# A change to a kernel

A Trainium2 kernel in Tile. Each change is traced through the code before it is run; then its result is given, and at the end why.

## The inputs

From the reference program:

~~~python
kernel_name = 'mk_prb_d1_jaxref_r4_ea2a1b'
~~~

The reference program's inputs, by name, type and shape:

~~~text
L0_attn_u: float32 [1, 2048, 1024]
L0_attn_Lambda_ri: float32 [64, 2]
L0_attn_p_ri: float32 [64, 2]
L0_attn_q_ri: float32 [64, 2]
L0_attn_Vc_ri: float32 [64, 64, 2]
L0_attn_Ct_ri: float32 [1, 64, 2]
L0_attn_Bp: float32 [64, 1]
L0_attn_D: float32 [1]
L0_attn_log_step: float32 [1]
L0_ffn_gate_Wq: int32 [2752, 512]
L0_ffn_up_Wq: int32 [2752, 512]
L0_ffn_down_Wq: int32 [1024, 1376]
L0_ffn_gate_scale: float32 [2752, 16]
L0_ffn_gate_zero: float32 [2752, 16]
L0_ffn_up_scale: float32 [2752, 16]
L0_ffn_up_zero: float32 [2752, 16]
L0_ffn_down_scale: float32 [1024, 43]
L0_ffn_down_zero: float32 [1024, 43]
~~~

## The kernel

This version passes the check below.

~~~python
import numpy as np
import concourse.bass as bass
from concourse import mybir
F16 = mybir.dt.float16
F32 = mybir.dt.float32
I32 = mybir.dt.int32
AF = mybir.ActivationFunctionType
ALU = mybir.AluOpType
PSUM = bass.MemoryType.PSUM
DRAM = bass.MemoryType.DRAM
P = 128
T = 2048
H = 1024
INTER = 2752
NPAIR = 10
NJ = 21
N_GRAN = 2 * NJ + 1 + 2 * NPAIR + 2
G_MIX = 2 * NJ
G_WD = G_MIX + 1
S4_AT = 8
N0, N1 = 50, 4
BEHIND = {4: 14, 8: (1, 1, 4)}
WD_AT = (4, 5, 6, 7, 12, 13, 14, 15, 16, 17)
XS_AT = range(10, 16)
XS_ORDER = (0, 1, 3, 4, 5, 7)
G_WP = G_WD + 2 * NPAIR
XS = 64.0
WS = 1024.0
HS = 4.0
KS = 64.0
EPS = 1e-5
OFF = np.array([64 * b + 2 * (31 - r) + n for b in range(2) for n in range(2) for r in range(32)])
PROD = {1: (0, 3), 2: (1, 1), 3: (6, 0), 4: (3, 6), 5: (2, 2), 6: (5, 5), 7: (4, 4)}
GROUPS = [(0, 4), (4, 7), (7, 10)]
class Engine:
    def __init__(self, tc, engine):
        self.tc, self.engine, self.pin = tc, engine, False
    def __getattr__(self, name):
        method = getattr(self.engine, name)
        def issue(*args, **kw):
            ins = method(*args, **kw)
            return self.tc.keep_in_program_order(ins) if self.pin else ins
        return issue
def build(nc, tc, x, xp, raw_d, sz_d, par_d, vct_d, tab_d, csrow_d, out):
    from contextlib import ExitStack
    es = ExitStack()
    with es:
        pool = lambda name, **k: es.enter_context(tc.tile_pool(name=name, **k))
        dr = pool("dr", bufs=1, space=DRAM)
        cst = pool("cst", bufs=1)
        u8 = pool("u8", bufs=14)
        hp_ = pool("h", bufs=10)
        hfp = pool("hf", bufs=3)
        psp = pool("ps", bufs=8, space=PSUM)
        XSP = [[dr.tile([P, 2, 4, 512], F16, name=f"XSP{c}{f}") for f in range(4)] for c in range(2)]
        HSP = [dr.tile([7, P, NPAIR, 1024], F16, name=f"HSP{c}") for c in range(2)]
        HPL = [dr.tile([P, 2, 3, 512], F16, name=f"HPL{c}") for c in range(2)]
        WDN = dr.tile([7, P, NPAIR, 1024], F16, name="WDN")
        WPN = dr.tile([P, 2, 2048], F16, name="WPN")
        KP = dr.tile([2, 1280], F16, name="KP")
        def htile(name):
            return hp_.tile([P, 512], F32, tag="h", name=name)
        def bank(name):
            return psp.tile([P, 512], F32, tag="ps", name=name)
        V, A = Engine(tc, nc.vector), Engine(tc, nc.scalar)
        SP, G, PE = Engine(tc, nc.sync), nc.gpsimd, nc.tensor
        warm = cst.tile([P, 1], F32, name="warm")
        G.memset(warm, 0.0)
        A.activation(warm, warm, AF.Silu)
        mhalf = cst.tile([P, 1], F32, name="mhalf")
        G.memset(mhalf, -0.5)
        xf = {}
        def xtile(cp, f):
            if (cp, f) not in xf:
                xf[cp, f] = u8.tile([P, 2, 4, 512], F16, tag="u8", name=f"x{cp}_{f}")
            return xf[cp, f]
        def split(dst, src):
            A.copy(dst[:, 0], src)
            V.tensor_tensor(dst[:, 1], src, dst[:, 0], ALU.subtract)
        def to_xt(cp, f, s, src):
            SP.dma_start_transpose(
                xtile(cp, f).rearrange("p a b c -> p (a b) c")[:, :, s * P : (s + 1) * P],
                src.rearrange("p a b -> p (a b)"),
            )
        def piece(name):
            return hfp.tile([P, 2, 2, 512], F16, tag="hf", name=name)
        xin = {}
        def fetch(*ts):
            for t in ts:
                xin[t] = u8.tile([P, 2048], F32, tag="u8", name=f"n{t}")
                SP.dma_start(xin[t][:, 0:1024], xp[t * P : (t + 1) * P, :])
        rs, los = {}, {}
        def norm_stat(t):
            st = cst.tile([P, 2, 6], F32, tag="st", bufs=3, name=f"st{t}")
            for i in range(2):
                V.bn_stats(st[:, i, :], xin[t][:, 512 * i : 512 * i + 512])
            mv = cst.tile([P, 2], F32, tag="mv", bufs=3, name=f"mv{t}")
            V.bn_aggr(mv, st)
            r = rs[t] = cst.tile([P, 2], F32, tag="rs", bufs=3, name=f"rs{t}")
            G.tensor_scalar(r[:, 0:1], mv[:, 1:2], EPS, XS**-2, ALU.add, ALU.mult)
            G.tensor_tensor(r[:, 0:1], r[:, 0:1], mhalf, ALU.pow)
            G.tensor_scalar(r[:, 1:2], mv[:, 0:1], r[:, 0:1], -1.0, ALU.mult, ALU.mult)
        def halves(t):
            pc = xin[t][:, 1024:2048].bitcast(F16).rearrange("p (a b c) -> p a b c", a=2, b=2)
            return xin[t][:, 0:1024].rearrange("p (a b) -> p a b", a=2), pc
        def norm_hi(t):
            xv, pc = halves(t)
            A.activation(xv, xv, AF.Identity, bias=rs[t][:, 1:2], scale=rs[t][:, 0:1])
            A.copy(pc[:, :, 0], xv)
        def norm_lo(t):
            xv, pc = halves(t)
            los[t] = V.tensor_tensor(pc[:, :, 1], xv, pc[:, :, 0], ALU.subtract)
            cp, c, s = t // 8, t // 4 % 2, t % 4
            for i in range(2):
                to_xt(cp, (3, 1, 7, 0)[2 * c + i], s, pc[:, i])
        def norm(t):
            norm_stat(t)
            norm_hi(t)
            norm_lo(t)
        def combine(cp, half):
            ks = slice(2 * half, 2 * half + 2)
            hl = lambda f: [xtile(cp, f)[:, i, ks, :] for i in range(2)]
            a, c = (piece(f"{n}{cp}{half}").rearrange("p a b c -> p (a b c)").bitcast(F32)
                    .rearrange("p (a b) -> p a b", a=2) for n in ("ta", "tc"))
            def put(f, src):
                d = hl(f)
                A.copy(d[0], src)
                los[cp, half, f] = V.tensor_tensor(d[1], src, d[0], ALU.subtract)
            (h11, l11), (h12, l12), (h21, l21), (h22, l22) = (hl(f) for f in (3, 7, 1, 0))
            V.tensor_tensor(a, h12, h11, ALU.subtract)
            V.tensor_tensor(a, a, l12, ALU.add)
            V.tensor_tensor(a, a, l11, ALU.subtract)
            put(2, a)
            V.tensor_tensor(a, h22, a, ALU.subtract)
            V.tensor_tensor(a, a, l22, ALU.add)
            put(5, a)
            V.tensor_tensor(c, h21, a, ALU.subtract)
            V.tensor_tensor(c, c, l21, ALU.add)
            put(6, c)
            V.tensor_tensor(a, a, h11, ALU.subtract)
            V.tensor_tensor(a, a, l11, ALU.subtract)
            put(4, a)
        ea = ExitStack()
        with ea:
            poola = lambda name, **k: ea.enter_context(tc.tile_pool(name=name, **k))
            wfp = poola("wf", bufs=4)
            natp = poola("nat", bufs=2)
            dqp = poola("dq", bufs=2)
            rawt = {}
            def load_raw(gi):
                raw = dqp.tile([P, 16, 32], I32, tag="raw", name=f"raw{gi}")
                ld = SP if gi < 4 or gi == G_MIX else G
                ld.dma_start(raw, raw_d[gi].rearrange("p (a b) -> p a b", a=16))
                sz = dqp.tile([P, 2, 16], F32, tag="sz", bufs=4, name=f"sz{gi}")
                ld.dma_start(sz, sz_d[gi])
                return raw, sz
            def unpack(gi):
                raw, sz = load_raw(gi) if gi not in rawt else rawt.pop(gi)
                w = dqp.tile([P, 7, 256], F32, tag="w", bufs=2, name=f"w{gi}")
                wv = w.rearrange("p a b -> p (a b)")[:, 0:1024]
                q = wv.bitcast(I32).rearrange("p (a b c) -> p a b c", a=16, b=2)
                V.tensor_scalar(q[:, :, 0, :], raw, 4, 15, ALU.logical_shift_right, ALU.bitwise_and)
                V.tensor_scalar(q[:, :, 1, :], raw, 15, None, ALU.bitwise_and)
                return w, sz
            def scale_v(w, sz):
                w3 = w.rearrange("p a b -> p (a b)")[:, 0:1024].rearrange("p (a b) -> p a b", a=16)
                bc = lambda k: sz[:, k].unsqueeze(2).to_broadcast([P, 16, 64])
                V.tensor_tensor(w3, w3.bitcast(I32), bc(1), ALU.subtract)
                V.scalar_tensor_tensor(w3, w3, WS, bc(0), ALU.mult, ALU.mult)
            def scale_a(gi, w, sz):
                wv = w.rearrange("p a b -> p (a b)")
                sc = dqp.tile([P, 2, 16], F32, tag="sc", name=f"sc{gi}")
                G.tensor_scalar(sc[:, 0], sz[:, 0], WS, None, ALU.mult)
                G.tensor_tensor(sz[:, 1], sz[:, 1], sc[:, 0], ALU.mult)
                G.tensor_scalar(sc[:, 1], sz[:, 1], -1.0, None, ALU.mult)
                for g in range(16):
                    A.activation(
                        wv[:, 64 * g : 64 * g + 64], wv[:, 64 * g : 64 * g + 64].bitcast(I32), AF.Identity,
                        bias=sc[:, 1, g : g + 1], scale=sc[:, 0, g : g + 1],
                    )
            def dequant(gi, on_act=True):
                w, sz = unpack(gi)
                if on_act:
                    scale_a(gi, w, sz)
                else:
                    scale_v(w, sz)
                return w
            def factors(gi, w, b_side):
                op = ALU.subtract if b_side else ALU.add
                V.tensor_tensor(w[:, 4], w[:, 0], w[:, 2], ALU.subtract)
                V.tensor_tensor(w[:, 2], w[:, 2], w[:, 3], op)
                if b_side:
                    V.tensor_tensor(w[:, 5], w[:, 0], w[:, 2], ALU.subtract)
                else:
                    V.tensor_tensor(w[:, 5], w[:, 2], w[:, 0], ALU.subtract)
                V.tensor_tensor(w[:, 6], w[:, 1], w[:, 5], ALU.subtract)
                nat = natp.tile([P, 7, 2, 256], F16, tag="nat", name=f"nat{gi}")
                split(nat.rearrange("p f a b -> p a f b"), w)
                return nat
            def plain_hi(gi, w):
                nat = natp.tile([P, 2, 1024], F16, tag="nat", name=f"natp{gi}")
                A.copy(nat[:, 0], w.rearrange("p a b -> p (a b)")[:, :1024])
                return nat
            def plain_lo(nat, w):
                V.tensor_tensor(nat[:, 1], w.rearrange("p a b -> p (a b)")[:, :1024], nat[:, 0], ALU.subtract)
            def plain_t(gi, nat):
                wf = wtile(gi)
                last[0] = SP.dma_start_transpose(wf[:, 0:16, :], nat.rearrange("p a b -> p (a b)"))
                return wf
            def mix_t(nat):
                for i in range(2):
                    SP.dma_start_transpose(wtile(i)[:, 16:24, :], nat[:, i])
            wft = {}
            def wtile(gi):
                if gi not in wft:
                    wft[gi] = wfp.tile([P, 28, P], F16, tag="wf", name=f"wf{gi}")
                return wft[gi]
            last = [None]
            def keep_x(cp, f):
                with tc.issue_after(last[0].ins):
                    SP.dma_start(XSP[cp][f], xf[cp, (3, 1, 7, 0)[f]])
            def load_w(j):
                r = []
                for gi in (2 * j, 2 * j + 1):
                    if gi in BEHIND:
                        with tc.issue_after(los[BEHIND[gi]].ins):
                            w, sz = unpack(gi)
                        scale_a(gi, w, sz)
                    else:
                        w = dequant(gi)
                    nat = factors(gi, w, False)
                    wf = wtile(gi)
                    last[0] = SP.dma_start_transpose(wf, nat.rearrange("p a b c -> p (a b c)"))
                    r.append(wf)
                return r
            def load_wd(p):
                for kq in range(2):
                    gi = G_WD + 2 * p + kq
                    nat = factors(gi, dequant(gi), True)
                    SP.dma_start(
                        WDN[:, :, p, 512 * kq : 512 * kq + 512].rearrange("f p c -> p f c"),
                        nat.rearrange("p f a b -> p f (a b)"),
                    )
            def load_wp(i):
                gi = G_WP + i
                w = dequant(gi)
                nat = plain_hi(gi, w)
                plain_lo(nat, w)
                SP.dma_start(WPN[:, i, :], nat.rearrange("p a b -> p (a b)"))
            PASS = ((0, 0), (0, 1), (1, 0))
            def plain(ps, w, cp, c, by_tile=False):
                xt = [xtile(cp, f) for f in ((3, 1), (7, 0))[c]]
                for ts in [slice(s * P, s * P + P) for s in range(4)] if by_tile else [slice(0, 512)]:
                    if by_tile and ts.start:
                        idle(N1)
                    for k in range(8):
                        for n, (wi, xi) in enumerate(PASS):
                            PE.matmul(ps[:, ts], w(k, wi), xt[k // 4][:, xi, k % 4, ts],
                                      start=(k == 0 and n == 0), stop=(k == 7 and n == 2))
            def mix(cp, c, by_tile=False):
                ps = bank(f"mix{cp}{c}")
                plain(ps, lambda k, wi: wtile(wi)[:, 16 + k, :], cp, c, by_tile)
                return ps
            def mix_h(cp, c, ps):
                hi = slice(64, 128)
                sa = htile(f"msa{cp}{c}")
                A.activation(sa[hi], ps[0:64], AF.Silu, scale=1.0 / (XS * WS))
                V.scalar_tensor_tensor(sa[hi], ps[hi], HS / (XS * WS), sa[hi], ALU.mult, ALU.mult)
                pc = htile(f"mpc{cp}{c}").bitcast(F16).rearrange("p (a b) -> p a b", a=2)
                A.copy(pc[hi, 0], sa[hi])
                V.tensor_tensor(pc[hi, 1], sa[hi], pc[hi, 0], ALU.subtract)
                SP.dma_start(HPL[cp][0:64, c, 2, :], pc[hi, 0])
                SP.dma_start(HPL[cp][64:128, c, 2, :], pc[hi, 1])
            slots = {}
            def gate_up(j, cp, wf):
                def prod(i, ps, start, stop):
                    fa, fb = PROD[i]
                    xt = xtile(cp, fb)
                    for kt in range(4):
                        for n, (wi, xi) in enumerate(PASS):
                            PE.matmul(
                                ps, wf[kt // 2][:, 4 * fa + 2 * wi + kt % 2, :], xt[:, xi, kt, :],
                                start=(start and kt == 0 and n == 0), stop=(stop and kt == 3 and n == 2),
                                skip_group_check=not start,
                            )
                nm = f"{j}_{cp}"
                isc = 1.0 / (XS * WS)
                bA, bB = bank("A" + nm), bank("B" + nm)
                prod(1, bA, True, True)
                u2 = htile("u2_" + nm)
                A.copy(u2, bA)
                prod(6, bB, True, True)
                V.tensor_tensor(u2, bB, u2, ALU.add)
                prod(2, bA, False, True)
                sa = htile("sa_" + nm)
                A.activation(sa, bA, AF.Silu, scale=isc)
                bC = bank("C" + nm)
                prod(7, bC, True, True)
                u3 = htile("u3_" + nm)
                V.tensor_tensor(u3, bC, u2, ALU.add)
                bD = bank("D" + nm)
                prod(5, bD, True, True)
                hb = htile("hb_" + nm)
                V.tensor_tensor(hb, bD, u3, ALU.add)
                prod(4, bC, False, True)
                ha = htile("ha_" + nm)
                V.tensor_tensor(ha, bC, u2, ALU.add)
                V.scalar_tensor_tensor(ha, ha, HS * isc, sa, ALU.mult, ALU.mult)
                prod(3, bD, False, True)
                V.tensor_tensor(u2, bD, u2, ALU.add)
                A.activation(u2, u2, AF.Silu, scale=isc)
                V.scalar_tensor_tensor(hb, hb, HS * isc, u2, ALU.mult, ALU.mult)
                finish_h(j, cp, ha, hb)
            def gate_up_plain(j, cp, c, wf):
                nm = f"{j}_{cp}{c}"
                isc = 1.0 / (XS * WS)
                bg, bu = bank("g" + nm), bank("u" + nm)
                for m, ps in ((0, bg), (1, bu)):
                    plain(ps, lambda k, wi: wf[k % 4 // 2][:, 8 * wi + 4 * m + k // 4 * 2 + k % 2, :], cp, c)
                h = htile("h_" + nm)
                A.activation(h, bg, AF.Silu, scale=isc)
                V.scalar_tensor_tensor(h, bu, HS * isc, h, ALU.mult, ALU.mult)
                return h
            def finish_h(j, cp, ha, hb):
                nm = f"{j}_{cp}"
                if j == NJ - 1:
                    pc = piece("hpl" + nm)
                    split(pc[:, 0], ha)
                    split(pc[:, 1], hb)
                    SP.dma_start(HPL[cp][:, :, 0:2, :], pc)
                    return
                if j % 2 == 0:
                    slots[cp] = (ha, hb)
                    return
                s0, s2 = slots.pop(cp)
                s1, s3 = ha, hb
                pr = j // 2
                def emit(f0, srcs):
                    pc = piece(f"hf{nm}_{f0}")
                    for i, s in enumerate(srcs):
                        split(pc[:, i], s)
                    n = len(srcs)
                    SP.dma_start(
                        HSP[cp][f0 : f0 + n, :, pr, :].rearrange("f p c -> p f c"),
                        pc[:, :n].rearrange("p f a b -> p f (a b)"),
                    )
                emit(0, (s0, s1))
                s4 = htile("s4_" + nm)
                V.tensor_tensor(s4, s0, s2, ALU.subtract)
                V.tensor_tensor(s2, s2, s3, ALU.add)
                V.tensor_tensor(s0, s2, s0, ALU.subtract)
                V.tensor_tensor(s1, s1, s0, ALU.subtract)
                emit(5, (s0, s1))
                emit(2, (s2, s3))
                emit(4, (s4,))
            s4p = cst.tile([P, 208], F32, name="s4p")
            sm, wx, cf, tmp = s4p[:, 0:32], s4p[:, 32:36], s4p[:, 36:44], s4p[:, 44:46]
            sv = s4p[:, 48:112].rearrange("p (a b) -> p a b", a=8)
            w12 = s4p[:, 112:208].rearrange("p (a b) -> p a b", a=12)
            sgn, ebase = sm[:, 26:27], sm[:, 27:28]
            def s4_coefficients():
                vct = dqp.tile([P, 512], F32, tag="raw", name="s4v")
                SP.dma_start(sm[:, 0:28], par_d)
                SP.dma_start(vct[0:64, 0:257], vct_d)
                G.tensor_scalar(sm[:, 30:31], sm[:, 25:26], -1.0, None, ALU.mult)
                G.tensor_tensor(sm[:, 31:32], ebase, sm[:, 30:31], ALU.pow)
                G.tensor_scalar(sm[:, 28:29], sm[:, 31:32], 2.0, None, ALU.mult)
                G.tensor_scalar(sm[:, 29:31], sm[:, 16:18], -1.0, None, ALU.mult)
                pb = bank("s4b")
                PE.matmul(pb[:, 0:1], vct[0:64, 0:128], vct[0:64, 256:257], start=True, stop=True)
                PE.matmul(pb[:, 1:2], vct[0:64, 128:256], vct[0:64, 256:257], start=True, stop=True)
                V.tensor_tensor(wx[:, 0:1], pb[:, 0:1], sgn, ALU.mult)
                V.tensor_tensor(wx[:, 1:2], sm[:, 22:23], sgn, ALU.mult)
                V.tensor_copy(wx[:, 2:3], pb[:, 1:2])
                V.tensor_copy(wx[:, 3:4], sm[:, 23:24])
                for a in range(2):
                    ur, ui = sm[:, 18 + 2 * a : 19 + 2 * a], sm[:, 19 + 2 * a : 20 + 2 * a]
                    V.tensor_scalar(tmp, wx[:, 2:4], ui, None, ALU.mult)
                    V.scalar_tensor_tensor(cf[:, 2 * a : 2 * a + 2], wx[:, 0:2], ur, tmp, ALU.mult, ALU.add)
                    V.tensor_scalar(tmp, wx[:, 0:2], ui, None, ALU.mult)
                    V.scalar_tensor_tensor(cf[:, 4 + 2 * a : 6 + 2 * a], wx[:, 2:4], ur, tmp, ALU.mult, ALU.subtract)
            def s4_cauchy(qt):
                work = natp.tile([P, 4, 256], F32, tag="nat", name=f"s4n{qt}")
                cs, sn, di, d2 = (work[:, i] for i in range(4))
                SP.dma_start(cs, csrow_d[0, 256 * qt : 256 * qt + 256].partition_broadcast(P))
                SP.dma_start(sn, csrow_d[1, 256 * qt : 256 * qt + 256].partition_broadcast(P))
                V.tensor_scalar(sn, sn, sm[:, 28:29], None, ALU.mult)
                V.scalar_tensor_tensor(di, cs, sm[:, 30:31], sn, ALU.mult, ALU.add)
                V.tensor_scalar(cs, cs, sm[:, 29:30], None, ALU.mult)
                V.tensor_tensor(d2, di, di, ALU.mult)
                V.tensor_tensor(sn, cs, cs, ALU.mult)
                V.tensor_tensor(d2, d2, sn, ALU.add)
                V.reciprocal(d2, d2)
                V.tensor_tensor(sn[0:64], cs[0:64], d2[0:64], ALU.mult)
                V.scalar_tensor_tensor(sn[64:128], di[64:128], -1.0, d2[64:128], ALU.mult, ALU.mult)
                rr = sn.rearrange("p (a b) -> p b a", b=8)
                ps = bank(f"s4s{qt}")
                rows = slice(32 * qt, 32 * qt + 32)
                for l1 in range(8):
                    PE.matmul(ps[rows, 8 * l1 : 8 * l1 + 8], rr[:, l1, :], cf, start=True, stop=True)
                V.tensor_copy(s4p[rows, 48:112], ps[rows, 0:64])
            def s4_kernel():
                big = dqp.tile([P, 1280], F32, tag="w", name="s4a")
                tab, tab2, z = big[:, 0:512], big[:, 512:784], big[:, 784:1168]
                SP.dma_start(tab, tab_d[0])
                SP.dma_start(tab2[0:8], tab_d[1, 0:8, 0:272])
                co, si = sm[:, 0:8], sm[:, 8:16]
                S = lambda i: sv[:, :, i]
                W = lambda i: w12[:, i, :]
                tt = V.tensor_tensor
                M, AD, SB = ALU.mult, ALU.add, ALU.subtract
                tt(W(0), S(1), S(2), M)
                tt(W(2), S(5), S(6), M)
                tt(W(0), W(0), W(2), SB)
                tt(W(1), S(1), S(6), M)
                tt(W(2), S(5), S(2), M)
                tt(W(1), W(1), W(2), AD)
                tt(W(0), W(0), co, M)
                tt(W(1), W(1), co, M)
                tt(W(3), S(3), co, M)
                V.tensor_scalar(W(3), W(3), 1.0, None, AD)
                tt(W(4), S(7), co, M)
                tt(W(5), W(3), W(3), M)
                tt(W(2), W(4), W(4), M)
                tt(W(5), W(5), W(2), AD)
                V.reciprocal(W(5), W(5))
                tt(W(6), W(0), W(3), M)
                tt(W(2), W(1), W(4), M)
                tt(W(6), W(6), W(2), AD)
                tt(W(6), W(6), W(5), M)
                tt(W(6), S(0), W(6), SB)
                tt(W(7), W(1), W(3), M)
                tt(W(2), W(0), W(4), M)
                tt(W(7), W(7), W(2), SB)
                tt(W(7), W(7), W(5), M)
                tt(W(7), S(4), W(7), SB)
                tt(W(8), W(6), co, M)
                tt(W(2), W(7), si, M)
                tt(W(8), W(8), W(2), SB)
                tt(W(9), W(7), co, M)
                tt(W(2), W(6), si, M)
                tt(W(9), W(9), W(2), AD)
                py = bank("s4y")
                pk = py[0:8, 256:384]
                PE.matmul(py[0:8, 0:256], W(8), tab[:, 0:256], start=True, stop=False)
                PE.matmul(py[0:8, 0:256], W(9), tab[:, 256:512], start=False, stop=True)
                tc_, ts_ = tab2[0:8, 0:128], tab2[0:8, 128:256]
                yr, yi = py[0:8, 0:128], py[0:8, 128:256]
                zt = z[0:8, 256:384]
                tt(z[0:8, 0:128], yr, tc_, M)
                tt(zt, yi, ts_, M)
                tt(z[0:8, 0:128], z[0:8, 0:128], zt, SB)
                tt(z[0:8, 128:256], yr, ts_, M)
                tt(zt, yi, tc_, M)
                tt(z[0:8, 128:256], z[0:8, 128:256], zt, AD)
                PE.matmul(pk, tab2[0:8, 256:264], z[0:8, 0:128], start=True, stop=False)
                PE.matmul(pk, tab2[0:8, 264:272], z[0:8, 128:256], start=False, stop=True)
                k = z[:, 256:384]
                V.tensor_copy(k[0:8], pk)
                V.scalar_tensor_tensor(k[0:1, 0:1], sm[0:1, 24:25], KS, k[0:1, 0:1], M, AD)
                kh = cst.tile([8, 2, P], F16, tag="s4kh", name="s4kh")
                split(kh, k[0:8])
                zr = cst.tile([2, P], F16, tag="s4zr", name="s4zr")
                G.memset(zr, 0.0)
                SP.dma_start(KP[:, 0:128], zr)
                SP.dma_start(KP[:, 128:1152].rearrange("a (b c) -> b a c", b=8), kh)
            zero = cst.tile([P, 512], F16, name="zero")
            V.memset(zero, 0.0)
            pz = bank("zero")
            def idle(n):
                for _ in range(n):
                    PE.matmul(pz, zero[:, 0:P], zero, start=True, stop=True)
            idle(N0)
            V.pin = A.pin = SP.pin = True
            fetch(0)
            rawt[G_MIX] = load_raw(G_MIX)
            fetch(1, 2)
            rawt[0] = load_raw(0)
            fetch(3)
            norm_stat(0)
            wq, sq = unpack(G_MIX)
            rawt[1] = load_raw(1)
            fetch(4)
            norm_hi(0)
            scale_v(wq, sq)
            norm_stat(1)
            natm = plain_hi(G_MIX, wq)
            norm_lo(0)
            plain_lo(natm, wq)
            mix_t(natm)
            norm_hi(1)
            w0, s0 = unpack(0)
            norm_stat(2)
            norm_lo(1)
            fetch(5)
            rawt[2] = load_raw(2)
            norm_hi(2)
            w1, s1 = unpack(1)
            norm_stat(3)
            scale_v(w0, s0)
            norm_lo(2)
            rawt[3] = load_raw(3)
            fetch(6)
            norm_hi(3)
            scale_v(w1, s1)
            nat0 = plain_hi(0, w0)
            norm_lo(3)
            plain_lo(nat0, w0)
            wt = {0: [plain_t(0, nat0)]}
            fetch(7)
            nat1 = plain_hi(1, w1)
            norm_stat(4)
            plain_lo(nat1, w1)
            wt[0].append(plain_t(1, nat1))
            fetch(8)
            pm = mix(0, 0, by_tile=True)
            norm_hi(4)
            norm_stat(5)
            norm_hi(5)
            norm_lo(4)
            norm_stat(6)
            norm_hi(6)
            norm_lo(5)
            fetch(9)
            norm_stat(7)
            norm_hi(7)
            norm_lo(6)
            w2, s2 = unpack(2)
            scale_a(2, w2, s2)
            norm_lo(7)
            fetch(10, 11)
            w3, s3 = unpack(3)
            nat2 = plain_hi(2, w2)
            scale_v(w3, s3)
            plain_lo(nat2, w2)
            wt[1] = [plain_t(2, nat2)]
            nat3 = plain_hi(3, w3)
            plain_lo(nat3, w3)
            wt[1].append(plain_t(3, nat3))
            norm_stat(8)
            V.pin = A.pin = SP.pin = False
            fetch(12)
            mix_h(0, 0, pm)
            def norms(i0, i1):
                for i in range(i0, i1):
                    if i > 8:
                        norm_stat(i)
                    norm_hi(i)
                    norm_lo(i)
                    if i + 5 < 16:
                        fetch(i + 5)
            h0a = gate_up_plain(0, 0, 0, wt[0])
            mix_h(0, 1, mix(0, 1))
            finish_h(0, 0, h0a, gate_up_plain(0, 0, 1, wt[0]))
            norms(8, 12)
            norms(12, 16)
            h1a = gate_up_plain(1, 0, 0, wt[1])
            finish_h(1, 0, h1a, gate_up_plain(1, 0, 1, wt[1]))
            combine(0, 0)
            mix_h(1, 0, mix(1, 0))
            h0b = gate_up_plain(0, 1, 0, wt[0])
            keep_x(0, 2)
            combine(0, 1)
            mix_h(1, 1, mix(1, 1))
            finish_h(0, 1, h0b, gate_up_plain(0, 1, 1, wt[0]))
            wt[2] = load_w(2)
            wt[3] = load_w(3)
            keep_x(1, 2)
            combine(1, 0)
            combine(1, 1)
            h1b = gate_up_plain(1, 1, 0, wt[1])
            finish_h(1, 1, h1b, gate_up_plain(1, 1, 1, wt[1]))
            gate_up(2, 0, wt[2])
            gate_up(3, 0, wt[3])
            for j in range(2, NJ):
                if 3 <= j < NJ - 1:
                    wt[j + 1] = load_w(j + 1)
                if j > 3:
                    gate_up(j, 0, wt[j])
                if j in WD_AT:
                    load_wd(WD_AT.index(j))
                gate_up(j, 1, wt[j])
                if j == NJ - 2:
                    load_wp(0)
                    load_wp(1)
                if j in XS_AT:
                    keep_x(*divmod(XS_ORDER[j - XS_AT[0]], 4))
                if j == S4_AT:
                    s4_coefficients()
                elif S4_AT < j < S4_AT + 5:
                    s4_cauchy(j - S4_AT - 1)
                elif j == S4_AT + 5:
                    s4_kernel()
        bp = pool("b", bufs=1)
        band = bp.tile([P, 2, 1024], F16, name="band")
        for b in range(2):
            for n in range(2):
                p0 = 64 * b + 32 * n
                base = KP[:, 128 - 64 * b - 62 - n :]
                src = bass.AP(base.tensor, base.offset, [[2, 32], [base.ap[0][0], 2], [1, 1024]])
                SP.dma_start(band[p0 : p0 + 32], src)
        wp = bp.tile([P, 2, 2, 1024], F16, name="wp")
        SP.dma_start_transpose(
            wp.rearrange("p a b (c d) -> p (a b c) d", d=P), WPN.rearrange("p a b -> p (a b)")
        )
        osc = 1.0 / (HS * WS)
        def add_split(dst, srcs, op):
            (h0, l0), (h1, l1) = srcs
            n = dst.shape[2]
            t = htile("t")[:, 0:n]
            V.tensor_tensor(t, h0, h1, op)
            V.tensor_tensor(t, t, l0, ALU.add)
            V.tensor_tensor(t, t, l1, op)
            V.tensor_copy(dst[:, 0], t)
            V.tensor_tensor(dst[:, 1], t, dst[:, 0], ALU.subtract)
        diff = bp.tile([P, 2, 768], F16, name="diff")
        for d0, a0, b0 in ((0, 128, 384), (384, 640, 384)):
            a, b = ([band[:, i, c : c + 384] for i in range(2)] for c in (a0, b0))
            add_split(diff[:, :, d0 : d0 + 384], (a, b), ALU.subtract)
        def load_conv(cp):
            hpl = bp.tile([P, 2, 3, 512], F16, tag="hpl", bufs=1, name=f"hpl{cp}")
            SP.dma_start(hpl, HPL[cp])
            xc = []
            for c in range(2):
                for kh in range(2):
                    xt = bp.tile([P, 2, 4, 512], F16, tag="xc", bufs=4, name=f"xc{cp}{c}{kh}")
                    SP.dma_start(xt, XSP[cp][2 * c + kh])
                    xc.append(xt)
            for c in range(2):
                xs = hfp.tile([P, 2, 2, 512], F16, tag="hf", name=f"xs{cp}{c}")
                for k in range(2):
                    a, b = ([xc[2 * c][:, i, m, :] for i in range(2)] for m in (k, k + 2))
                    add_split(xs[:, :, k, :], (a, b), ALU.add)
                xc.append(xs)
            return hpl, xc
        def load_factor(cp, i):
            fa, fb = PROD[i]
            wd, hh = [], []
            for g0, g1 in GROUPS:
                n = g1 - g0
                w = u8.tile([P, n, 2, 2, 256], F16, tag="u8", name=f"wd{cp}_{i}_{g0}")
                SP.dma_start_transpose(
                    w.rearrange("p n a b (c d) -> p (n a b c) d", d=P),
                    WDN[fb, :, g0:g1, :].rearrange("p n c -> p (n c)"),
                )
                wd.append(w)
                h = u8.tile([P, n, 2, 512], F16, tag="u8", name=f"hd{cp}_{i}_{g0}")
                SP.dma_start(h.rearrange("p n a b -> p n (a b)"), HSP[cp][fa, :, g0:g1, :])
                hh.append(h)
            return wd, hh
        PASS = ((0, 0), (0, 1), (1, 0))
        SEQ = (1, 2, 6, 7, 4, 5, 3)
        REST = {2: (0, 0), 4: (1, 0), 5: (1, 1), 3: (0, 1)}
        def product(ps, wd, hh, q, stop):
            for gi, (g0, g1) in enumerate(GROUPS):
                for n in range(g1 - g0):
                    for k, (hi, wi) in enumerate(PASS):
                        PE.matmul(
                            ps.rearrange("p (a b) -> p a b", a=2),
                            hh[gi][:, n, hi, q * P : (q + 1) * P], wd[gi][:, n, :, wi, :],
                            start=(g0 + n == 0 and k == 0), stop=(stop and g1 == NPAIR and n == g1 - g0 - 1 and k == 2),
                        )
        def rest(ps, hpl, xc, c, hh, q):
            again = (c, hh) == REST[5]
            ts = slice(q * P, (q + 1) * P)
            cols = slice(512 * hh, 512 * hh + 512)
            for hi, wi in PASS:
                PE.matmul(ps, hpl[:, c, hi, ts], wp[:, 0, wi, cols], start=False, stop=False, skip_group_check=again)
            PE.matmul(ps, hpl[:, c, 2, ts], wp[:, 1, 0, cols], start=False, stop=False, skip_group_check=again)
            PE.matmul(ps, hpl[0:64, c, 2, ts], wp[0:64, 1, 1, cols], start=False, stop=False, skip_group_check=again)
            if hh:
                xt = xc[2 * c]
                for k in range(2):
                    for xi, bi in PASS:
                        PE.matmul(ps[:, 0:256], xt[:, xi, k + 2, ts], diff[:, bi, P - P * k : P - P * k + 256],
                                  start=False, stop=False, skip_group_check=again)
                for k in range(2):
                    for xi, bi in PASS:
                        PE.matmul(ps[:, 256:512], xt[:, xi, k, ts], diff[:, bi, 512 - P * k : 768 - P * k],
                                  start=False, stop=False, skip_group_check=again)
            xt = xc[2 * c + hh]
            for k in range(4):
                for n, (xi, bi) in enumerate(PASS):
                    PE.matmul(ps[:, P * k : 512], xt[:, xi, k, ts], band[:, bi, 0 : 512 - P * k],
                              start=False, stop=(k == 3 and n == 2), skip_group_check=again)
        def common(xs, name, q):
            pc = bank(name)
            for k in range(2):
                for n, (xi, bi) in enumerate(PASS):
                    PE.matmul(pc[:, 0:256], xs[:, xi, k, q * P : (q + 1) * P], band[:, bi, 512 - P * k : 768 - P * k],
                              start=(k == 0 and n == 0), stop=(k == 1 and n == 2))
            return pc
        def finish(ps, u, cp, c, hh, q, pc=None):
            t0 = 1024 * cp + 512 * c + P * q
            cols = slice(512 * hh, 512 * hh + 512)
            o = htile(f"o{cp}{c}{hh}{q}")
            SP.dma_start(o, x[t0 : t0 + P, cols])
            if hh:
                uv = u.rearrange("p (a b) -> p a b", a=2)
                V.tensor_tensor(uv, uv, pc[:, 0:256].unsqueeze(1).to_broadcast([P, 2, 256]), ALU.add)
            V.scalar_tensor_tensor(o, ps, osc, o, ALU.mult, ALU.add)
            V.scalar_tensor_tensor(o, u, osc, o, ALU.mult, ALU.add)
            SP.dma_start(out[t0 : t0 + P, cols], o)
        for cp in range(2):
            u2, u3 = {}, {}
            hpl = xc = None
            for i in SEQ:
                wd, hh = load_factor(cp, i)
                if i == 1:
                    hpl, xc = load_conv(cp)
                banks = {}
                for q in range(4):
                    ps = banks[q] = bank(f"o{cp}_{i}_{q}")
                    product(ps, wd, hh, q, i not in REST or i == 5)
                    if i in REST and i != 5:
                        rest(ps, hpl, xc, *REST[i], q)
                    if i == 1:
                        u2[q] = htile(f"v2_{cp}{q}")
                        A.copy(u2[q], ps)
                    elif i == 2:
                        finish(ps, u2[q], cp, 0, 0, q)
                    elif i == 6:
                        V.tensor_tensor(u2[q], ps, u2[q], ALU.add)
                    elif i == 7:
                        u3[q] = htile(f"v3_{cp}{q}")
                        V.tensor_tensor(u3[q], ps, u2[q], ALU.add)
                    elif i == 4:
                        finish(ps, u3[q], cp, 1, 0, q)
                    elif i == 5:
                        V.tensor_tensor(u2[q], ps, u2[q], ALU.add)
                    else:
                        finish(ps, u2[q], cp, 0, 1, q, common(xc[4], f"c{cp}0{q}", q))
                if i == 5:
                    for q in range(4):
                        rest(banks[q], hpl, xc, *REST[5], q)
                        finish(banks[q], u3[q], cp, 1, 1, q, common(xc[5], f"c{cp}1{q}", q))
def _blocks(a):
    n = a.shape[1] // P
    return a.reshape(a.shape[0], n, P)[:, :, OFF].reshape(a.shape[0], n * P)
def _packed(w):
    return w.reshape(w.shape[0], -1, 32)[:, :, ::-1]
def _granules(i):
    gq, uq, dq = (_packed(i[f"L0_ffn_{n}_Wq"]) for n in ("gate", "up", "down"))
    par = {n: (i[f"L0_ffn_{n}_scale"], i[f"L0_ffn_{n}_zero"]) for n in ("gate", "up", "down")}
    raw = np.empty((N_GRAN, P, 512), np.int32)
    sz = np.empty((N_GRAN, P, 2, 16), np.float32)
    def rows(n, q, r, kh, kq):
        g = slice(8 * kh + 4 * kq, 8 * kh + 4 * kq + 4)
        return q[r][:, g].reshape(P, 128), [a[r][:, g] for a in par[n]]
    for j in range(NJ):
        r = P * j + OFF
        for kq in range(2):
            b = [rows(n, q, r, kh, kq) for n, q in (("gate", gq), ("up", uq)) for kh in range(2)]
            raw[2 * j + kq] = np.concatenate([v[0] for v in b], 1)
            for k in range(2):
                sz[2 * j + kq, :, k] = np.concatenate([v[1][k] for v in b], 1)
    r = P * NJ + OFF[:64]
    raw[G_MIX] = np.concatenate([gq[r], uq[r]]).reshape(P, 512)
    for k in range(2):
        sz[G_MIX, :, k] = np.concatenate([par["gate"][k][r], par["up"][k][r]])
    for p in range(NPAIR):
        for kq in range(2):
            for s, (odd, hh) in enumerate(((1, 1), (1, 0), (0, 1), (0, 0))):
                for m in range(2):
                    r = P * (4 * hh + 2 * kq + m) + np.arange(P)
                    g = slice(4 * p + 2 * odd, 4 * p + 2 * odd + 2)
                    gi, c = G_WD + 2 * p + kq, 2 * s + m
                    raw[gi, :, 64 * c : 64 * c + 64] = dq[r][:, g].reshape(P, 64)
                    for k in range(2):
                        sz[gi, :, k, 2 * c : 2 * c + 2] = par["down"][k][r][:, g]
    for t, g in enumerate(((40, 41), (42, 42))):
        g = list(g)
        for hb in range(8):
            r = P * hb + np.arange(P)
            raw[G_WP + t, :, 64 * hb : 64 * hb + 64] = dq[r][:, g].reshape(P, 64)
            for k in range(2):
                sz[G_WP + t, :, k, 2 * hb : 2 * hb + 2] = par["down"][k][r][:, g]
    return raw, sz
def _tables():
    l = np.arange(H)
    csrow = np.stack([np.cos(np.pi * l / H), np.sin(np.pi * l / H)])
    a = np.arange(P)
    th = 2 * np.pi * np.outer(a, a) / P
    c, s = np.cos(th), np.sin(th)
    tab = np.zeros((2, P, 512))
    tab[0] = np.concatenate([c, s, -s, c], 1)
    tw = 2 * np.pi * np.outer(np.arange(8), a) / H
    d8 = 2 * np.pi * np.outer(np.arange(8), np.arange(8)) / 8
    tab[1, :8, :272] = np.concatenate(
        [np.cos(tw), np.sin(tw), np.cos(d8) * KS / H, -np.sin(d8) * KS / H], 1)
    small = np.zeros((P, 18))
    phi = np.pi * (np.arange(8)[None] + 8 * a[:, None]) / H
    small[:, 0:8], small[:, 8:16] = np.cos(phi), np.sin(phi)
    small[:64, 16], small[64:, 16] = 1, -1
    small[:, 17] = np.e
    return [v.astype(np.float32) for v in (csrow, tab, small)]
def kernel(**inputs):
    import concourse.bacc as _bacc
    import concourse.tile as _tile
    from concourse.bass_utils import run_bass_kernel_spmd as _run
    i = {k: np.asarray(v) for k, v in inputs.items()}
    x = i["L0_attn_u"].reshape(T, H)
    lam, p, q, vc = (i[f"L0_attn_{n}_ri"] for n in ("Lambda", "p", "q", "Vc"))
    ct = i["L0_attn_Ct_ri"].reshape(64, 2)
    both = lambda a: np.concatenate([a, a])
    raw, sz = _granules(i)
    csrow, tab, small = _tables()
    vr, vi = vc[..., 0].T, vc[..., 1].T
    wvec = np.stack([np.concatenate([p[:, 0], p[:, 1]]), np.concatenate([p[:, 1], p[:, 0]])], 1)
    dls = np.broadcast_to(np.concatenate([i["L0_attn_D"], i["L0_attn_log_step"]]), (P, 2))
    arrays = {
        "x": x,
        "xp": _blocks(x),
        "raw": raw,
        "sz": sz,
        "par": np.concatenate([small[:, 0:16], both(lam), both(np.concatenate([ct, q], 1)), wvec, dls, small[:, 16:18]], 1),
        "vct": np.concatenate([vr, vi, vi, vr, i["L0_attn_Bp"]], 1),
        "tab": tab,
        "csrow": csrow,
    }
    arrays = {k: np.ascontiguousarray(v) for k, v in arrays.items()}
    nc = _bacc.Bacc("TRN2", target_bir_lowering=False, num_devices=1)
    args = [
        nc.dram_tensor(f"in_{k}", a.shape, mybir.dt.from_np(a.dtype), kind="ExternalInput").ap()
        for k, a in arrays.items()
    ]
    out = nc.dram_tensor("out", (T, H), F32, kind="ExternalOutput").ap()
    with _tile.TileContext(nc, schedule_with_timeline_sim=True) as tc:
        build(nc, tc, *args, out)
    r = _run(nc, [{f"in_{k}": a for k, a in arrays.items()}], core_ids=[0])
    return r.results[0]["out"].reshape(1, T, H)
~~~

## The check

Each version is built for the chip and then run in the instruction-level simulator with its race detector on. The run must end, and the outputs must be finite and agree with the reference within bounds. A version can fail by a data race, a semaphore race, a deadlock, NaN or inf, wrong values, a read of memory that it has not written, or a refusal by the build. The simulator fills memory that was never written with NaN and refuses most reads of bytes that still belong to an earlier tile. Tile gives a tile its slot at its first write; tiles of one tag take their slots in the order in which the code first writes them, while other ready work may be reordered; a deadlock over slots is found when the kernel is built.

## Change 1, to the kernel above

~~~diff
--- before.py
+++ after.py
@@ -19,7 +19,7 @@
 G_WD = G_MIX + 1
 S4_AT = 8
 N0, N1 = 50, 4
-BEHIND = {4: 14, 8: (1, 1, 4)}
+BEHIND = {8: (1, 0, 4)}
 WD_AT = (4, 5, 6, 7, 12, 13, 14, 15, 16, 17)
 XS_AT = range(10, 16)
 XS_ORDER = (0, 1, 3, 4, 5, 7)
@@ -541,22 +541,24 @@
             V.pin = A.pin = SP.pin = False
             fetch(12)
             mix_h(0, 0, pm)
-            def norms(i0, i1):
+            nxt = [13]
+            def norms(i0, i1, ahead=5):
                 for i in range(i0, i1):
                     if i > 8:
                         norm_stat(i)
                     norm_hi(i)
                     norm_lo(i)
-                    if i + 5 < 16:
-                        fetch(i + 5)
+                    while nxt[0] <= min(i + ahead, 15):
+                        fetch(nxt[0])
+                        nxt[0] += 1
             h0a = gate_up_plain(0, 0, 0, wt[0])
             mix_h(0, 1, mix(0, 1))
             finish_h(0, 0, h0a, gate_up_plain(0, 0, 1, wt[0]))
             norms(8, 12)
+            h1a = gate_up_plain(1, 0, 0, wt[1])
+            combine(0, 0)
             norms(12, 16)
-            h1a = gate_up_plain(1, 0, 0, wt[1])
             finish_h(1, 0, h1a, gate_up_plain(1, 0, 1, wt[1]))
-            combine(0, 0)
             mix_h(1, 0, mix(1, 0))
             h0b = gate_up_plain(0, 1, 0, wt[0])
             keep_x(0, 2)
~~~

### Trace

1. The diff, in order.
 - `BEHIND` loses key 4 and key 8 now names `(1, 0, 4)`: it alters which `los` entry granule 8's unpack is issued after.
 - `norms` gets `ahead=5` and a counter `nxt = [13]`: it issues the fetches of n13 to n15, tag `u8`.
 - `h1a = gate_up_plain(1, 0, 0, wt[1])` and `combine(0, 0)` now stand between `norms(8, 12)` and `norms(12, 16)`. This touches tags `u8`, `hf`, `h` and two PSUM banks. No shape changes.

2. `BEHIND`. Granule 8 is loaded by `load_w(4)`, at loop trip j=3. `los[1, 0, 4]` is set by the last `put(4, a)` of `combine(1, 0)`, before the loop, so the key exists. Granule 4 now takes `dequant(gi)`, whose `unpack` and `scale_a` are the same two calls without the extra edge. `raw4` and its scales are written by `load_raw` before being read. This closes.

3. The fetch counter. At i=8, `min(13, 15)` fetches n13. At i=9 comes n14, at i=10 n15, and at i=11 nothing, since `nxt` is 16. In the second call nothing is left either. `fetch(12)` stands before, so n0 to n15 are each fetched once, and before their `norm_stat`. The old order of these fetches is kept.

4. Does `combine(0, 0)` read finished bytes? It reads halves of x0_3, x0_7, x0_1, x0_0, written by `norm_lo(0)` to `norm_lo(7)`, all earlier in the code. Tile orders these reads after the transposes. The temporaries `ta00` and `tc00` are two of three `hf` slots and end with `put(4, a)`. No emit piece of `finish_h(1, 0, ...)` precedes them now. This closes.

5. Slots of tag `u8`: 14. The tenants are the 16 tiles n0 to n15 and the tiles from `xtile`. Order of first writes from n12 on, by the code:
 - `norm_lo(8)`: cp=1, c=0, so x1_3 and x1_1;
 - n13, n14, n15;
 - `combine(0, 0)`: `put` of 2, 5, 6, 4, so x0_2, x0_5, x0_6, x0_4;
 - `norm_lo(12)`: `c = 12 // 4 % 2` = 1, so f is 7 and then 0: x1_7, x1_0.

 Before the change x1_7 and x1_0 came ahead of the four combine tiles.

6. Count after x0_4 has its slot. n0 to n11 can be gone, as t=8 to 11 only needs x1_3 and x1_1. Held are x0_3, x0_1, x0_7, x0_0 (4), x0_2, x0_5, x0_6, x0_4 (4), x1_3, x1_1 (2), and n12 to n15 (4). That is 14 of 14.

7. Can one of n12 to n15 leave first? For each, `to_xt(cp, (3, 1, 7, 0)[2 * c + i], s, pc[:, i])` reads its own slot and writes x1_7 for i=0, x1_0 for i=1. A release needs both transposes, hence both destination slots. None of the four can leave while x1_0 has no slot.

8. Can an x0 tile leave? x0_7 is not among the second members of `PROD`; its readers are `mix(0, 1)`, the cp=0, c=1 plain products, both cp=0 combines and `keep_x(0, 2)`. If the scheduler moves these ahead, one slot frees, and x1_7 takes it. x1_0 still needs another one.

9. The other seven x0 tiles are all read by `gate_up(j, 0, ...)` through j=20 (`fb` covers 3, 1, 0, 6, 2, 5, 4). Those products need new `wf` tiles from four slots, held by wf0 to wf3. wf0 leaves only after `gate_up_plain(0, 1, 1, wt[0])`, whose `plain` reads x1_7 and x1_0. x1_3 and x1_1 are likewise needed by the cp=1 products through the loop. So no reordering yields the sixteenth slot: x1_0 waits for a release that itself waits for x1_0.

10. Is the passing order free of this? With x1_7 and x1_0 before `combine(0, 0)`, the count at x1_0 is x0 (4) + x1 (4) + n12 to n15 (4) = 12, so the transposes run and n12 to n15 leave before the combine tiles fill the pool. The new order inverts exactly this.

11. Remaining place: `h1a` uses banks `g` and `u` and one `h` tile, with `wt[1]` already written; it holds nothing in `u8` beyond its readers. No race appears there, as Tile supplies the semaphores.

12. Forecast: the slot cycle of steps 6 to 9 is met on every schedule and is found when the kernel is built, before any value is computed. The expected failure is a deadlock over `u8` slots.

Verdict before the run: it deadlocks (chance of passing: 4 in 100).

### Result

The version deadlocked.

~~~text
DeadlockException: Deadlock detected!
Tile x1_0_795 (needed by I-796, InstDmaTransposeAnt from kernel.py::41) is waiting for a slot of tag 'u8' of pool 'u8' (bufs=14); all of that tag's slots are held by n12_501, n13_657, n14_673, n15_689, x0_0_415, x0_1_207, x0_2_763, x0_3_205, x0_4_778, x0_5_768, x0_6_773, x1_1_655, x1_3_653, x1_7_793.
Tile wf4_1145 (needed by I-1146, InstDmaTransposeAnt from kernel.py::41) is waiting for a slot of tag 'wf' of pool 'wf' (bufs=4); all of that tag's slots are held by wf0_210, wf1_212, wf2_485, wf3_490.
Tile raw10_1969 (needed by I-1970, InstDMACopy from kernel.py::153) is waiting for a slot of tag 'raw' of pool 'dq' (bufs=2); all of that tag's slots are held by raw8_1767, raw9_1803.
Tile nat6_1214 (needed by I-1215, InstTensorCopy from kernel.py::41) is waiting for a slot of tag 'nat' of pool 'nat' (bufs=2); all of that tag's slots are held by nat4_1142, nat5_1178.
Tile sc10_1976 (needed by I-1977, InstTensorScalarPtr from kernel.py::173) is waiting for a slot of tag 'sc' of pool 'dq' (bufs=2); all of that tag's slots are held by sc8_1774, sc9_1810.
Tile sz12_2319 (needed by I-2320, InstDMACopy from kernel.py::155) is waiting for a slot of tag 'sz' of pool 'dq' (bufs=4); all of that tag's slots are held by sz10_1971, sz11_2007, sz43_2146, sz44_2181.
If the tiles on a line above must be live at the same time, raise bufs= for their tag or give some of them another tag.
  line 830, in kernel: with _tile.TileContext(nc, schedule_with_timeline_sim=True) as tc:
~~~

## Trying a fix

Steps 6 to 9 found this: the message's holders for x1_0_795 are n12 to n15, eight x0 tiles, x1_1 and x1_3, plus x1_7_793, which took the one freed slot. The x0_7 absent from the list left, as step 8 allowed. Two fewer early fetches supply the room.

~~~diff
--- before.py
+++ after.py
@@ -555,5 +555,5 @@
             mix_h(0, 1, mix(0, 1))
             finish_h(0, 0, h0a, gate_up_plain(0, 0, 1, wt[0]))
-            norms(8, 12)
+            norms(8, 12, ahead=2)
             h1a = gate_up_plain(1, 0, 0, wt[1])
             combine(0, 0)
~~~

With `ahead=2` only n13 is fetched before `combine(0, 0)`; n14 and n15 follow `norm_lo(12)`. At x1_0 the count is eight x0 tiles, four x1 tiles, n12 and n13: 14 of 14, without needing x0_7 to leave. Both n tiles can then leave for n14 and n15. The margin is zero, and the later combines on cp=1 are tight too, but their tile order is the passing one. Chance of passing: 86 in 100.

The patched version passed the check.

The pass confirms that the slot cycle is gone and that the moved `combine(0, 0)` and the changed `BEHIND` build and run here, though not on a chip. It does not show that zero margin is needed. The paragraph before the patch says "eight x0 tiles"; the message lists seven. The patch cures the fault and gives up the early fetch of n14 and n15. Whether the patch passes while x0_7 keeps its slot was not tested alone.

## Why change 1 failed

The check's rule decides it: tiles of one tag take slots in the code order of their first writes, and a holder leaves only after its last use. In the first kernel the norms that release the n tiles stood ahead of the combine, so the cp=1 destinations had slots before the combine's four outputs asked for theirs.

On a chip. The build stops while the instructions are being ordered, so no program exists and nothing reaches a chip.

The trace in hindsight. Steps 5 to 9 decided it, and the message bears out the holders they give, with x1_7 in the slot that x0_7 left.

Two slips do not touch the outcome. Step 4 says that `ta00` and `tc00` "end with `put(4, a)`"; that holds for `ta00`, but the last use of `tc00` is in `put(6, c)`. Step 5 says "The tenants are the 16 tiles n0 to n15 and the tiles from `xtile`", but `load_factor` also takes `wd` and `hd` tiles from tag `u8`, later. The "sixteenth slot" of step 9 is only loose wording: the pool has 14 slots, and x1_0 is the sixteenth tile counted with x0_7.

The counts of step 6 and step 10 hold. The result settles step 8's doubt: the slot of x0_7 does free. The message is raised at the `with` line of the TileContext, after the code was traced: raw8 is listed, so step 2's key exists, and the ids of n13, n14 and n15 keep step 3's order.

The deadlocked build computed no value. The patched version, which keeps the edits of steps 2 and 4 and the `h1a` move of step 11, ran and passed; it fetches n14 and n15 later than step 3 describes.

To carry over. When a block that first writes long-lived tiles moves ahead of one whose tiles let others in the same tag be released, list the tag's first writes in the new order and count live tiles against `bufs`. Then follow whether every holder's release needs the waiting tile, directly or through other full tags such as `wf`; a holder that can leave without it frees a slot.
